# Output-store completion tracking in a hand-synchronised adaLN block kernel: per-buffer semaphores and a pair index passed to every engine's slot function

A Trainium2 kernel in raw Bass, reviewed for correctness before it was run.

## The reference

~~~python
import numpy as np
import jax
import jax.numpy as jnp
def _softmax(x, axis=-1):
    return jax.nn.softmax(x, axis=axis)
def _gelu(x):
    return jax.nn.gelu(x, approximate=True)
def _silu(x):
    return jax.nn.silu(x)
def _sigmoid(x):
    return jax.nn.sigmoid(x)
def _layernorm(x, axis=-1, eps=1e-05):
    m = jnp.mean(x, axis=axis, keepdims=True)
    v = jnp.var(x, axis=axis, keepdims=True)
    return (x - m) / jnp.sqrt(v + eps)
def _scatter_add(tgt, idx, src, axis=0):
    return tgt.at[idx].add(src)
def _segment_sum(src, seg, n):
    return jax.ops.segment_sum(src, seg, n)
kernel_name = 'mk_adaln_d1_jaxref_r8_7c14a1'
def setup_inputs(seed: int=0):
    np.random.seed(seed)
    _w = jnp.asarray
    def _L0_attn_setup():
        import jax, jax.numpy as jnp
        import numpy as np
        DIM, SSM, RNN = (128, 64, 128)
        key = jax.random.key(seed)
        ks = jax.random.split(key, 16)
        s = 0.02
        B, N = (8, 256)
        return {'x': jax.random.normal(ks[0], (B, N, DIM), jnp.float32), 'A': jax.random.normal(ks[1], (SSM, SSM), jnp.float32) * s, 'Bw': jax.random.normal(ks[2], (SSM, DIM), jnp.float32) * s, 'Bb': jnp.zeros((SSM,), jnp.float32), 'Cw': jax.random.normal(ks[3], (DIM, SSM), jnp.float32) * s, 'Cb': jnp.zeros((DIM,), jnp.float32), 'Dw': jax.random.normal(ks[4], (DIM, DIM), jnp.float32) * s, 'Db': jnp.zeros((DIM,), jnp.float32), 'W_ih': jax.random.normal(ks[5], (3 * RNN, DIM), jnp.float32) * s, 'b_ih': jnp.zeros((3 * RNN,), jnp.float32), 'W_hh': jax.random.normal(ks[6], (3 * RNN, RNN), jnp.float32) * s, 'b_hh': jnp.zeros((3 * RNN,), jnp.float32), 'proj_w': jax.random.normal(ks[7], (DIM, RNN), jnp.float32) * s, 'proj_b': jnp.zeros((DIM,), jnp.float32), 'gate_w': jax.random.normal(ks[8], (2, DIM), jnp.float32) * s, 'gate_b': jnp.zeros((2,), jnp.float32)}
    _L0_attn_in = _L0_attn_setup()
    def _L0_ffn_setup():
        import jax, jax.numpy as jnp
        import numpy as np
        B, S, H, E, DFF = (4, 512, 128, 8, 512)
        key = jax.random.key(seed)
        k0, k1, k2, k3 = jax.random.split(key, 4)
        hidden_states = jax.random.normal(k0, (B, S, H), dtype=jnp.float32)
        gate_w = jax.random.normal(k1, (E, H), dtype=jnp.float32) * 0.02
        w1 = jax.random.normal(k2, (E, H, DFF), dtype=jnp.float32) * 0.02
        b1 = jnp.zeros((E, DFF), dtype=jnp.float32)
        w2 = jax.random.normal(k3, (E, DFF, H), dtype=jnp.float32) * 0.02
        b2 = jnp.zeros((E, H), dtype=jnp.float32)
        return {'hidden_states': hidden_states, 'gate_w': gate_w, 'w1': w1, 'b1': b1, 'w2': w2, 'b2': b2}
    _L0_ffn_in = _L0_ffn_setup()
    _L0_c = _w((lambda *s: np.random.randn(*s).astype(np.float32) * 0.05)(8, 128))
    _L0_wmod = _w((lambda *s: np.random.randn(*s).astype(np.float32) * 0.05)(128, 6 * 128) * 128 ** (-0.5))
    _d = {'L0_attn_x': _L0_attn_in['x'], 'L0_attn_A': _L0_attn_in['A'], 'L0_attn_Bw': _L0_attn_in['Bw'], 'L0_attn_Bb': _L0_attn_in['Bb'], 'L0_attn_Cw': _L0_attn_in['Cw'], 'L0_attn_Cb': _L0_attn_in['Cb'], 'L0_attn_Dw': _L0_attn_in['Dw'], 'L0_attn_Db': _L0_attn_in['Db'], 'L0_attn_W_ih': _L0_attn_in['W_ih'], 'L0_attn_b_ih': _L0_attn_in['b_ih'], 'L0_attn_W_hh': _L0_attn_in['W_hh'], 'L0_attn_b_hh': _L0_attn_in['b_hh'], 'L0_attn_proj_w': _L0_attn_in['proj_w'], 'L0_attn_proj_b': _L0_attn_in['proj_b'], 'L0_attn_gate_w': _L0_attn_in['gate_w'], 'L0_attn_gate_b': _L0_attn_in['gate_b'], 'L0_ffn_gate_w': _L0_ffn_in['gate_w'], 'L0_ffn_w1': _L0_ffn_in['w1'], 'L0_ffn_b1': _L0_ffn_in['b1'], 'L0_ffn_w2': _L0_ffn_in['w2'], 'L0_ffn_b2': _L0_ffn_in['b2'], 'L0_c': _L0_c, 'L0_wmod': _L0_wmod}
    _x0 = _d['L0_attn_x']
    _d['L0_attn_x'] = jax.random.normal(jax.random.fold_in(jax.random.key(seed), 1), (8, 512, 128), dtype=_x0.dtype)
    del _x0
    return _d
def reference(L0_attn_x, L0_attn_A, L0_attn_Bw, L0_attn_Bb, L0_attn_Cw, L0_attn_Cb, L0_attn_Dw, L0_attn_Db, L0_attn_W_ih, L0_attn_b_ih, L0_attn_W_hh, L0_attn_b_hh, L0_attn_proj_w, L0_attn_proj_b, L0_attn_gate_w, L0_attn_gate_b, L0_ffn_gate_w, L0_ffn_w1, L0_ffn_b1, L0_ffn_w2, L0_ffn_b2, L0_c, L0_wmod):
    def _L0_attn_ref(x, A, Bw, Bb, Cw, Cb, Dw, Db, W_ih, b_ih, W_hh, b_hh, proj_w, proj_b, gate_w, gate_b):
        import jax, jax.numpy as jnp
        import numpy as np
        DIM, SSM, RNN = (128, 64, 128)
        B, N, D = x.shape
        R = W_hh.shape[1]
        bx = jnp.einsum('bnd,sd->bns', x, Bw) + Bb
        dx = jnp.einsum('bnd,ed->bne', x, Dw) + Db
        gx = jax.nn.sigmoid(jnp.einsum('bnd,gd->bng', x, gate_w) + gate_b)
        ih = jnp.einsum('bnd,rd->bnr', x, W_ih) + b_ih
        bx_t = jnp.swapaxes(bx, 0, 1)
        dx_t = jnp.swapaxes(dx, 0, 1)
        gx_t = jnp.swapaxes(gx, 0, 1)
        ih_t = jnp.swapaxes(ih, 0, 1)
        h_ssm0 = jnp.zeros((B, A.shape[0]), x.dtype)
        h_rnn0 = jnp.zeros((B, R), x.dtype)
        def step(carry, inp):
            h_ssm, h_rnn = carry
            bxt, dxt, gxt, iht = inp
            h_ssm = jax.nn.silu(h_ssm @ A.T + bxt)
            y_ssm = h_ssm @ Cw.T + Cb + dxt
            hh = h_rnn @ W_hh.T + b_hh
            i_r, i_z, i_n = jnp.split(iht, 3, axis=-1)
            h_r, h_z, h_n = jnp.split(hh, 3, axis=-1)
            r = jax.nn.sigmoid(i_r + h_r)
            z = jax.nn.sigmoid(i_z + h_z)
            n = jnp.tanh(i_n + r * h_n)
            h_rnn = (1.0 - z) * n + z * h_rnn
            y_rnn = h_rnn @ proj_w.T + proj_b
            fused = gxt[:, :1] * y_ssm + gxt[:, 1:2] * y_rnn
            return ((h_ssm, h_rnn), fused)
        _, out = jax.lax.scan(step, (h_ssm0, h_rnn0), (bx_t, dx_t, gx_t, ih_t))
        return jnp.swapaxes(out, 0, 1)
    def _L0_ffn_ref(hidden_states, gate_w, w1, b1, w2, b2):
        import jax, jax.numpy as jnp
        import numpy as np
        B, S, H, E, DFF = (4, 512, 128, 8, 512)
        b, s, h = hidden_states.shape
        x = hidden_states.reshape(-1, h)
        gate_logits = x @ gate_w.T
        gate_probs = jax.nn.softmax(gate_logits, axis=-1)
        expert_idx = jnp.argmax(gate_probs, axis=-1)
        expert_w = jnp.take_along_axis(gate_probs, expert_idx[:, None], axis=1)[:, 0]
        out = jnp.zeros_like(x)
        n_experts = w1.shape[0]
        for e in range(n_experts):
            ye = jax.nn.relu(x @ w1[e] + b1[e]) @ w2[e] + b2[e]
            sel = (expert_idx == e)[:, None]
            out = out + jnp.where(sel, ye * expert_w[:, None], 0.0)
        return out.reshape(b, s, h)
    x = L0_attn_x
    mod = (_silu(L0_c) @ L0_wmod).reshape(L0_c.shape[0], 6, 1, -1)
    sa, ca, ga, sb, cb, gb = (mod[:, 0], mod[:, 1], mod[:, 2], mod[:, 3], mod[:, 4], mod[:, 5])
    ga = (2 * (ga >= 0) - 1) * jnp.maximum(jnp.abs(ga), 0.25)
    gb = (2 * (gb >= 0) - 1) * jnp.maximum(jnp.abs(gb), 0.25)
    h = _layernorm(x, axis=-1) * (1 + ca) + sa
    x = x + ga * _L0_attn_ref(h, L0_attn_A, L0_attn_Bw, L0_attn_Bb, L0_attn_Cw, L0_attn_Cb, L0_attn_Dw, L0_attn_Db, L0_attn_W_ih, L0_attn_b_ih, L0_attn_W_hh, L0_attn_b_hh, L0_attn_proj_w, L0_attn_proj_b, L0_attn_gate_w, L0_attn_gate_b)
    h = _layernorm(x, axis=-1) * (1 + cb) + sb
    x = x + gb * _L0_ffn_ref(h, L0_ffn_gate_w, L0_ffn_w1, L0_ffn_b1, L0_ffn_w2, L0_ffn_b2)
    return x
_drawn_inputs = setup_inputs
def setup_inputs(seed=0):
    import zlib
    import numpy as np
    out = dict(_drawn_inputs(seed))
    spreads = {'L0_attn_Bb': (0.0, 0.8),
     'L0_attn_Cb': (0.0, 0.571),
     'L0_attn_Db': (0.0, 0.614),
     'L0_attn_b_ih': (0.0, 0.8),
     'L0_attn_b_hh': (0.0, 0.8),
     'L0_attn_proj_b': (0.0, 0.582),
     'L0_attn_gate_b': (0.0, 0.8),
     'L0_ffn_b1': (0.0, 0.8),
     'L0_ffn_b2': (0.0, 0.8)}
    factors = {'L0_attn_A': 8.0,
     'L0_attn_Bw': 8.0,
     'L0_attn_Cw': 8.0,
     'L0_attn_W_ih': 8.0,
     'L0_attn_W_hh': 8.0,
     'L0_attn_proj_w': 8.0,
     'L0_attn_gate_w': 8.0,
     'L0_ffn_gate_w': 8.0,
     'L0_ffn_w1': 8.0,
     'L0_ffn_w2': 8.0}
    for name, (base, spread) in spreads.items():
        noise = np.random.default_rng([zlib.crc32(name.encode()), seed]).standard_normal(out[name].shape)
        drawn = base * np.exp(spread * noise) if base else spread * noise
        out[name] = jnp.asarray(drawn.astype(out[name].dtype))
    for name, factor in factors.items():
        out[name] = (out[name] * factor).astype(out[name].dtype)
    return out
~~~

## The kernel before

This version failed with a semaphore race:

~~~text
SemaphoreRace: Pool (I-257) waits for semaphore $167 stored >= 16, which can be met by SP (I-62) (incremented it to 16) and also by SP (I-64) (incremented it to 32): on hardware the wait may pass after either.
~~~

~~~python
import concourse.bass as bass
from concourse import mybir
from contextlib import ExitStack
F32 = mybir.dt.float32
BF16 = mybir.dt.bfloat16
ALU = mybir.AluOpType
ACT = mybir.ActivationFunctionType
AX = mybir.AxisListType
P = 128
B = 8
T = 16
NT = 32
SSM = 64
E = 8
FC = 4
EPS = 1e-5
STEP_COLS = 3 * B
KB = 9
W_HH, W_IH, W_B, W_DG = 0, 3 * P, 6 * P, 7 * P
W_PROJ = W_DG + P + 2
W_ROUTE = W_PROJ + P
W_MOD = W_ROUTE + E
W_ALL = W_MOD + 6 * P
BI_GATE, BI_OUT = 0, P
BI_B2 = BI_OUT + 2 * P + 2
BI_ALL = BI_B2 + E * P
C_ID, C_SCORE = 0, P
C_ALL = C_SCORE + E
K_IND, K_ONES, K_MASK = 0, T * STEP_COLS, T * STEP_COLS + P
K_ALL = K_MASK + 3
Y_S, Y_G, Y_R = 0, P, P + 2
FFN0 = 12
LOOP_FIRST, LOOP_TURNS = 4, 13
def adaln_kernel(nc, x, silu_in, weights, ssm_weights, w1, b1, w2, col_bias, bias_a, bias_b,
                 bias_const, const, out):
    ctx = ExitStack()
    with ctx:
        def sb(name, shape, dt=F32):
            return ctx.enter_context(nc.sbuf_tensor(name, shape, dt))
        def bank(name):
            return ctx.enter_context(nc.psum_tensor(name, [P, 512], F32))
        def sem(name):
            return ctx.enter_context(nc.semaphore(name))
        x_sb = sb("x_sb", [P, NT * P])
        w_sb = sb("w_sb", [P, W_ALL])
        ws_sb = sb("ws_sb", [SSM, SSM + P])
        w1_sb = sb("w1_sb", [P, E * FC * P])
        w2_sb = sb("w2_sb", [P, E * FC * P])
        b1_sb = sb("b1_sb", [P, E * FC])
        cb_sb = sb("cb_sb", [P, 3])
        const_sb = sb("const_sb", [P, C_ALL])
        ba_sb = sb("ba_sb", [KB, BI_ALL])
        bb_sb = sb("bb_sb", [KB, BI_ALL])
        bc_sb = sb("bc_sb", [KB, K_ALL])
        part_f = sb("part_f", [KB, BI_ALL])
        part_b = sb("part_b", [KB, BI_ALL], BF16)
        bias_bf = sb("bias_bf", [KB, BI_ALL], BF16)
        ind_bf = sb("ind_bf", [KB, T * STEP_COLS], BF16)
        ones_bf = sb("ones_bf", [KB, P], BF16)
        ct_sb = sb("ct_sb", [P, B])
        ct_sig = sb("ct_sig", [P, B])
        ct_tok = sb("ct_tok", [P, P])
        mod = sb("mod", [P, 6 * P])
        mod_a = sb("mod_a", [P, 2 * P])
        mod_s = sb("mod_s", [P, 2 * P])
        h_hist = sb("h_hist", [P, 2, P])
        s_hist = sb("s_hist", [SSM, 2, P])
        in_sb = sb("in_sb", [P, 2, P])
        sig_sb = sb("sig_sb", [P, 2, STEP_COLS])
        a1_sb = sb("a1_sb", [P, 2, B])
        a2_sb = sb("a2_sb", [P, 2, B])
        zh_sb = sb("zh_sb", [P, 2, B])
        n_sb = sb("n_sb", [P, 2, B])
        v_sb = sb("v_sb", [P, 2, B])
        eps = sb("eps", [P, 1])
        half = sb("half", [P, 1])
        st1 = sb("st1", [P, 6])
        ve1 = sb("ve1", [P, 1])
        ve2 = sb("ve2", [P, 1])
        mv1 = sb("mv1", [P, 2])
        rs1 = sb("rs1", [P, 1])
        xn1 = sb("xn1", [P, P])
        xc1 = sb("xc1", [P, P])
        h1 = sb("h1", [P, P])
        h1T = sb("h1T", [P, 2, P])
        g_sb = sb("g_sb", [P, 2])
        yr_sb = sb("yr_sb", [P, P])
        mix = sb("mix", [P, P])
        mixg = sb("mixg", [P, P])
        x1_sb = sb("x1_sb", [P, 2, P])
        st2 = sb("st2", [P, 6])
        mv2 = sb("mv2", [P, 2])
        rs2 = sb("rs2", [P, 1])
        xn2 = sb("xn2", [P, P])
        xc2 = sb("xc2", [P, P])
        h2 = sb("h2", [P, P])
        h2T = sb("h2T", [P, 2, P])
        lmax = sb("lmax", [P, 1])
        ld = sb("ld", [P, E])
        sp = sb("sp", [P, E])
        sn = sb("sn", [P, E])
        rn = sb("rn", [P, E])
        ex = sb("ex", [P, E])
        esum = sb("esum", [P, 1])
        prob = sb("prob", [P, 1])
        score = sb("score", [P, E])
        top = sb("top", [P, 1])
        sel = sb("sel", [P, 2, E])
        hid_a = sb("hid_a", [P, 2, P])
        hid_b = sb("hid_b", [P, 2, P])
        acc = sb("acc", [P, 2, P])
        accg = sb("accg", [P, P])
        o_sb = sb("o_sb", [P, 2, P])
        gate_bank = [bank("gate_bank0"), bank("gate_bank1")]
        hn_bank = bank("hn_bank")
        hid_bank = [bank("hid_bank_a"), bank("hid_bank_b")]
        y_bank = [bank("y_bank0"), bank("y_bank1")]
        work = bank("work")
        c_loaded, s_loaded, m_loaded = sem("c_loaded"), sem("s_loaded"), sem("m_loaded")
        x0_loaded, w_loaded, x_loaded = sem("x0_loaded"), sem("w_loaded"), sem("x_loaded")
        w1_loaded, w2_loaded = sem("w1_loaded"), sem("w2_loaded")
        bias_step, bias_ready = sem("bias_step"), sem("bias_ready")
        ct_sig_done, ct_done, ct_ready = sem("ct_sig_done"), sem("ct_done"), sem("ct_ready")
        mod_filled, mod_copied, mod_step, mod_ready = (
            sem("mod_filled"), sem("mod_copied"), sem("mod_step"), sem("mod_ready"))
        state_zeroed, half_set = sem("state_zeroed"), sem("half_set")
        rz_ready, hn_ready, sig_ready = sem("rz_ready"), sem("hn_ready"), sem("sig_ready")
        a1_done, a2_ready, hs_ready, zh_done = sem("a1_done"), sem("a2_ready"), sem("hs_ready"), sem("zh_done")
        tanh_ready, v_done, h_ready = sem("tanh_ready"), sem("v_done"), sem("h_ready")
        ve1_done, ve2_done, rs1_ready, rs2_ready = sem("ve1_done"), sem("ve2_done"), sem("rs1_ready"), sem("rs2_ready")
        ln1_step, ln1_ready, h1_step, h1_ready = sem("ln1_step"), sem("ln1_ready"), sem("h1_step"), sem("h1_ready")
        h1T_filled, h1T_ready, in_filled, in_ready = (
            sem("h1T_filled"), sem("h1T_ready"), sem("in_filled"), sem("in_ready"))
        y_filled, gates_ready, yr_ready, mix_ready = (
            sem("y_filled"), sem("gates_ready"), sem("yr_ready"), sem("mix_ready"))
        mixg_done, x1_ready, ln2_step, ln2_ready = sem("mixg_done"), sem("x1_ready"), sem("ln2_step"), sem("ln2_ready")
        h2_step, h2_ready, h2T_filled, h2T_ready = sem("h2_step"), sem("h2_ready"), sem("h2T_filled"), sem("h2T_ready")
        logits_filled, lmax_done, ld_ready, sp_ready = (
            sem("logits_filled"), sem("lmax_done"), sem("ld_ready"), sem("sp_ready"))
        route_step, sel_ready = sem("route_step"), sem("sel_ready")
        w1a_ready, w1b_ready, relu_a_ready, relu_b_ready = (
            sem("w1a_ready"), sem("w1b_ready"), sem("relu_a_ready"), sem("relu_b_ready"))
        w2_done, acc_done, accg_done, o_ready, stored = (
            sem("w2_done"), sem("acc_done"), sem("accg_done"), sem("o_ready"), sem("stored"))
        def ge(eng, s, n):
            if not isinstance(n, int) or n > 0:
                eng.wait_ge(s, n)
        def exists(tile):
            return not isinstance(tile, int) or 0 <= tile < NT
        def slots(eng, slot):
            for c in range(LOOP_FIRST):
                slot(c, c % 2)
            with eng.Fori(0, LOOP_TURNS) as i:
                for q in range(2):
                    slot(i * 2 + (LOOP_FIRST + q), q)
            for c in range(LOOP_FIRST + 2 * LOOP_TURNS, NT + 2):
                slot(c, c % 2)
        def ffn_steps(c, q, t, lag):
            n = t - FFN0 - lag
            back = 0
            while n < 0:
                n += T
                back += 1
            return c - 1 - back, (q + 1 + back) % 2, n
        def prev(q, t):
            return (q, (t - 1) * B) if t else (1 - q, (T - 1) * B)
        def gate_cols(t, g, n=1):
            return slice(t * STEP_COLS + g * B, t * STEP_COLS + (g + n) * B)
        def gate_tile(q, g):
            return gate_bank[q][:, 0:T * STEP_COLS].rearrange("p (t g b) -> p t g b", g=3, b=B)[:, :, g, :]
        mod_sa, mod_ca, mod_ga, mod_sb, mod_cb, mod_gb = (mod[:, k * P:(k + 1) * P] for k in range(6))
        ident = const_sb[:, C_ID:C_ID + P]
        ones_tok = ones_bf[:, :]
        block = ctx.enter_context(nc.Block())
        @block.sync
        def _(eng):
            eng.dma_start(ct_sb[:, :], silu_in[:, :]).then_inc(c_loaded, 16)
            eng.dma_start(x_sb[:, 0:P], x[:, 0:P]).then_inc(x0_loaded, 16)
            eng.dma_start(const_sb[:, :], const[:, :]).then_inc(s_loaded, 16)
            eng.dma_start(ws_sb[:, :], ssm_weights[:, :]).then_inc(s_loaded, 16)
            eng.dma_start(cb_sb[:, :], col_bias[:, :]).then_inc(s_loaded, 16)
            eng.dma_start(b1_sb[:, :], b1[:, :]).then_inc(s_loaded, 16)
            eng.dma_start(x_sb[:, P:], x[:, P:]).then_inc(x_loaded, 16)
            eng.dma_start(w1_sb[:, :], w1[:, :]).then_inc(w1_loaded, 16)
            eng.dma_start(w2_sb[:, :], w2[:, :]).then_inc(w2_loaded, 16)
            def slot(c, q):
                j = c - 2
                if exists(j):
                    ge(eng, o_ready, j + 1)
                    if isinstance(j, int):
                        dst = out[:, j * P:(j + 1) * P]
                    else:
                        dst = out[:, bass.ds(j * P, P)]
                    eng.dma_start(dst, o_sb[:, q, :]).then_inc(stored, 16)
            slots(eng, slot)
            eng.wait_ge(stored, 16 * NT)
        @block.gpsimd
        def _(eng):
            eng.memset(h_hist[:, 1, (T - 1) * B:], 0.0).then_inc(state_zeroed, 1)
            eng.memset(s_hist[:, 1, (T - 1) * B:], 0.0).then_inc(state_zeroed, 1)
            eng.memset(half[:, :], -0.5).then_inc(half_set, 1)
            eng.memset(eps[:, :], EPS).then_inc(half_set, 1)
            eng.wait_ge(half_set, 2)
            def rstd(j, mv, ve, rs, step, ve_done, rs_ready):
                ge(eng, step, 2 * j + 2)
                nc.gpsimd.tensor_tensor(ve[:, :], mv[:, 1:2], eps[:, :], ALU.add).then_inc(ve_done, 1)
                ge(eng, ve_done, j + 1)
                nc.gpsimd.tensor_tensor(rs[:, :], ve[:, :], half[:, :], ALU.pow).then_inc(rs_ready, 1)
            def pre(j):
                rstd(j, mv1, ve1, rs1, ln1_step, ve1_done, rs1_ready)
                if isinstance(j, int) and j == 0:
                    eng.wait_ge(mod_ready, 1)
                ge(eng, ln1_ready, j + 1)
                ge(eng, h1T_filled, j)
                nc.gpsimd.tensor_tensor(xc1[:, :], xn1[:, :], mod_ca, ALU.mult).then_inc(h1_step, 1)
                ge(eng, h1_step, j + 1)
                nc.gpsimd.tensor_tensor(h1[:, :], xc1[:, :], mod_sa, ALU.add).then_inc(h1_ready, 1)
            def slot(c, q):
                if exists(c + 1):
                    pre(c + 1)
                j = c - 1
                if exists(j):
                    ge(eng, mix_ready, j + 1)
                    nc.gpsimd.tensor_tensor(mixg[:, :], mix[:, :], mod_ga, ALU.mult).then_inc(mixg_done, 1)
                    ge(eng, mixg_done, j + 1)
                    xs = x_sb[:, j * P:(j + 1) * P] if isinstance(j, int) else x_sb[:, bass.ds(j * P, P)]
                    nc.gpsimd.tensor_tensor(x1_sb[:, 1 - q, :], mixg[:, :], xs, ALU.add).then_inc(x1_ready, 1)
                    rstd(j, mv2, ve2, rs2, ln2_step, ve2_done, rs2_ready)
                    ge(eng, ln2_ready, j + 1)
                    nc.gpsimd.tensor_tensor(xc2[:, :], xn2[:, :], mod_cb, ALU.mult).then_inc(h2_step, 1)
                    ge(eng, h2_step, j + 1)
                    nc.gpsimd.tensor_tensor(h2[:, :], xc2[:, :], mod_sb, ALU.add).then_inc(h2_ready, 1)
                j = c - 2
                if exists(j):
                    ge(eng, acc_done, E * (j + 1))
                    nc.gpsimd.tensor_tensor(accg[:, :], acc[:, q, :], mod_gb, ALU.mult).then_inc(accg_done, 1)
                    ge(eng, accg_done, j + 1)
                    ge(eng, stored, 16 * (j - 1))
                    nc.gpsimd.tensor_tensor(o_sb[:, q, :], accg[:, :], x1_sb[:, q, :], ALU.add).then_inc(o_ready, 1)
            pre(0)
            slots(eng, slot)
        @block.scalar
        def _(eng):
            eng.dma_start(w_sb[:, W_MOD:], weights[:, W_MOD:]).then_inc(m_loaded, 16)
            eng.dma_start(ba_sb[:, :], bias_a[:, :]).then_inc(w_loaded, 16)
            eng.dma_start(bb_sb[:, :], bias_b[:, :]).then_inc(w_loaded, 16)
            eng.dma_start(bc_sb[:, :], bias_const[:, :]).then_inc(w_loaded, 16)
            eng.dma_start(w_sb[:, 0:W_MOD], weights[:, 0:W_MOD]).then_inc(w_loaded, 16)
            eng.wait_ge(c_loaded, 16)
            nc.scalar.activation(ct_sig[:, :], ct_sb[:, :], ACT.Sigmoid).then_inc(ct_sig_done, 1)
            for k in range(2):
                eng.wait_ge(mod_filled, k + 1)
                nc.scalar.copy(mod[:, k * 3 * P:(k + 1) * 3 * P], gate_bank[k][:, 0:3 * P]).then_inc(mod_copied, 1)
            def pre_transposed(j, q):
                ge(eng, h1T_filled, j + 1)
                nc.scalar.copy(h1T[:, q, :], work[:, 0:P]).then_inc(h1T_ready, 1)
            def pre_input(j, q):
                ge(eng, in_filled, j + 1)
                nc.scalar.activation(in_sb[:, q, :], work[:, 0:P], ACT.Identity,
                                     bias=cb_sb[:, 0:1]).then_inc(in_ready, 1)
            def slot(c, q):
                for t in range(T):
                    g = c * T + t
                    if exists(c):
                        ge(eng, rz_ready, g + 1)
                        nc.scalar.activation(sig_sb[:, t % 2, :], gate_bank[q][:, gate_cols(t, 0, 3)],
                                             ACT.Sigmoid).then_inc(sig_ready, 1)
                    j, jq, s = ffn_steps(c, q, t, 1)
                    if exists(j):
                        ge(eng, w1a_ready, j * T + s + 1)
                        ge(eng, w2_done, j * T + s - 1)
                        u = s // 2 * FC + s % 2 * 2
                        nc.scalar.activation(hid_a[:, s % 2, :], hid_bank[0][:, 0:P], ACT.Relu,
                                             bias=b1_sb[:, u:u + 1]).then_inc(relu_a_ready, 1)
                    if exists(c + 1):
                        if t == 6:
                            pre_transposed(c + 1, 1 - q)
                        if t == 8:
                            pre_input(c + 1, 1 - q)
                    j = c - 1
                    if exists(j):
                        if t == 2:
                            ge(eng, y_filled, j + 1)
                            nc.scalar.activation(g_sb[:, :], work[:, Y_G:Y_G + 2], ACT.Sigmoid).then_inc(gates_ready, 1)
                            ge(eng, gates_ready, j + 1)
                            nc.scalar.activation(yr_sb[:, :], work[:, Y_R:Y_R + P], ACT.Copy,
                                                 scale=g_sb[:, 1:2]).then_inc(yr_ready, 1)
                        if t == 11:
                            ge(eng, h2T_filled, j + 1)
                            nc.scalar.copy(h2T[:, 1 - q, :], work[:, 0:P]).then_inc(h2T_ready, 1)
                        if t == 14:
                            ge(eng, ld_ready, j + 1)
                            ge(eng, sel_ready, j)
                            nc.scalar.activation(sp[:, :], ld[:, :], ACT.Sigmoid).then_inc(sp_ready, 1)
                            nc.scalar.activation(sn[:, :], ld[:, :], ACT.Sigmoid, scale=-1.0).then_inc(sp_ready, 1)
                    if exists(c):
                        ge(eng, a2_ready, g + 1)
                        nc.scalar.activation(n_sb[:, t % 2, :], a2_sb[:, t % 2, :], ACT.Tanh).then_inc(tanh_ready, 1)
            pre_transposed(0, 0)
            pre_input(0, 0)
            slots(eng, slot)
        @block.vector
        def _(eng):
            eng.wait_ge(ct_sig_done, 1)
            nc.vector.tensor_tensor(ct_sig[:, :], ct_sig[:, :], ct_sb[:, :], ALU.mult).then_inc(ct_done, 1)
            eng.wait_ge(ct_done, 1)
            nc.vector.tensor_copy(ct_tok[:, :].rearrange("p (t b) -> p t b", b=B),
                                  ct_sig[:, :].unsqueeze(1).to_broadcast([P, T, B])).then_inc(ct_ready, 1)
            def layer_norm(j, xs, st, mv, rs, xn, step, rs_ready, ready, part):
                if part == 0:
                    nc.vector.bn_stats(st[:, :], xs).then_inc(step, 1)
                if part == 1:
                    if isinstance(j, int):
                        ge(eng, step, 2 * j + 1)
                    nc.vector.bn_aggr(mv[:, :], st[:, :]).then_inc(step, 1)
                if part == 2:
                    ge(eng, rs_ready, j + 1)
                    nc.vector.tensor_scalar(xn[:, :], xs, mv[:, 0:1], rs[:, 0:1],
                                            ALU.subtract, ALU.mult).then_inc(ready, 1)
            def pre(j, part):
                xs = x_sb[:, j * P:(j + 1) * P] if isinstance(j, int) else x_sb[:, bass.ds(j * P, P)]
                if part == 2:
                    ge(eng, h1_step, j)
                layer_norm(j, xs, st1, mv1, rs1, xn1, ln1_step, rs1_ready, ln1_ready, part)
            eng.wait_ge(x0_loaded, 16)
            for part in range(3):
                pre(0, part)
            eng.wait_ge(mod_copied, 2)
            pair = mod[:, :].rearrange("p (s k n) -> p s k n", k=3, n=P)
            ma = mod_a[:, :].rearrange("p (s n) -> p s n", n=P)
            ms = mod_s[:, :].rearrange("p (s n) -> p s n", n=P)
            nc.vector.tensor_scalar(pair[:, :, 1, :], pair[:, :, 1, :], 1.0, None, ALU.add).then_inc(mod_step, 1)
            nc.vector.tensor_scalar(ms, pair[:, :, 2, :], 0.0, 2.0, ALU.is_ge, ALU.mult).then_inc(mod_step, 1)
            nc.vector.scalar_tensor_tensor(out=ma, in0=pair[:, :, 2, :], scalar=-1.0, in1=pair[:, :, 2, :],
                                           op0=ALU.mult, op1=ALU.max).then_inc(mod_step, 1)
            eng.wait_ge(mod_step, 3)
            nc.vector.tensor_scalar(ma, ma, 0.25, None, ALU.max).then_inc(mod_step, 1)
            eng.wait_ge(mod_step, 4)
            nc.vector.scalar_tensor_tensor(out=pair[:, :, 2, :], in0=ms, scalar=-1.0, in1=ma,
                                           op0=ALU.add, op1=ALU.mult).then_inc(mod_ready, 1)
            eng.wait_ge(w_loaded, 64)
            n = 0
            def step(ins):
                nonlocal n
                n += 1
                ins.then_inc(bias_step, 1)
                eng.wait_ge(bias_step, n)
            step(nc.vector.tensor_tensor(part_f[:, :], ba_sb[:, :], bb_sb[:, :], ALU.add))
            for k in range(3):
                mask = bc_sb[:, K_MASK + k:K_MASK + k + 1]
                step(nc.vector.tensor_copy(part_b[:, :], part_f[:, :]))
                if k == 0:
                    step(nc.vector.tensor_scalar(bias_bf[:, :], part_b[:, :], mask, None, ALU.mult))
                else:
                    step(nc.vector.scalar_tensor_tensor(out=bias_bf[:, :], in0=part_b[:, :], scalar=mask,
                                                        in1=bias_bf[:, :], op0=ALU.mult, op1=ALU.add))
                if k < 2:
                    step(nc.vector.tensor_tensor(part_f[:, :], part_f[:, :], part_b[:, :], ALU.subtract))
            step(nc.vector.tensor_copy(ind_bf[:, :], bc_sb[:, K_IND:K_IND + T * STEP_COLS]))
            nc.vector.tensor_copy(ones_bf[:, :], bc_sb[:, K_ONES:K_ONES + P]).then_inc(bias_ready, 1)
            eng.wait_ge(s_loaded, 64)
            eng.wait_ge(x_loaded, 16)
            eng.wait_ge(state_zeroed, 2)
            def route(j, jq, t):
                if t == 13:
                    ge(eng, logits_filled, j + 1)
                    nc.vector.reduce_max(lmax[:, :], work[:, 0:E], AX.X).then_inc(lmax_done, 1)
                    ge(eng, lmax_done, j + 1)
                    nc.vector.tensor_scalar(ld[:, :], work[:, 0:E], lmax[:, 0:1], None,
                                            ALU.subtract).then_inc(ld_ready, 1)
                if t == 14:
                    ge(eng, ld_ready, j + 1)
                    nc.vector.scalar_tensor_tensor(out=score[:, :], in0=ld[:, :], scalar=0.0,
                                                   in1=const_sb[:, C_SCORE:C_SCORE + E],
                                                   op0=ALU.is_ge, op1=ALU.mult).then_inc(route_step, 1)
                    ge(eng, route_step, 6 * j + 1)
                    nc.vector.reduce_max(top[:, :], score[:, :], AX.X).then_inc(route_step, 1)
                if t == 15:
                    ge(eng, sp_ready, 2 * j + 2)
                    nc.vector.reciprocal(rn[:, :], sn[:, :]).then_inc(route_step, 1)
                    ge(eng, route_step, 6 * j + 3)
                    nc.vector.tensor_tensor(ex[:, :], sp[:, :], rn[:, :], ALU.mult).then_inc(route_step, 1)
                    ge(eng, route_step, 6 * j + 4)
                    nc.vector.reduce_sum(esum[:, :], ex[:, :], AX.X).then_inc(route_step, 1)
                    ge(eng, route_step, 6 * j + 5)
                    nc.vector.reciprocal(prob[:, :], esum[:, :]).then_inc(route_step, 1)
                    ge(eng, route_step, 6 * j + 6)
                    nc.vector.tensor_scalar(sel[:, jq, :], score[:, :], top[:, 0:1], prob[:, 0:1],
                                            ALU.is_equal, ALU.mult).then_inc(sel_ready, 1)
            def slot(c, q):
                for t in range(T):
                    g = c * T + t
                    pq, pc = prev(q, t)
                    k = t % 2
                    cols = slice(t * B, (t + 1) * B)
                    if exists(c):
                        ge(eng, sig_ready, g + 1)
                        ge(eng, hn_ready, g + 1)
                        if t == 0:
                            ge(eng, in_ready, c + 1)
                        nc.vector.scalar_tensor_tensor(out=a1_sb[:, k, :], in0=hn_bank[:, 0:B],
                                                       scalar=cb_sb[:, 1:2], in1=sig_sb[:, k, 0:B],
                                                       op0=ALU.add, op1=ALU.mult).then_inc(a1_done, 1)
                        ge(eng, a1_done, g + 1)
                        nc.vector.tensor_tensor(a2_sb[:, k, :], a1_sb[:, k, :], in_sb[:, q, cols],
                                                ALU.add).then_inc(a2_ready, 1)
                        nc.vector.tensor_tensor(s_hist[:, q, cols], gate_bank[q][0:SSM, gate_cols(t, 2)],
                                                sig_sb[0:SSM, k, 2 * B:3 * B], ALU.mult).then_inc(hs_ready, 1)
                        ge(eng, h_ready, g)
                        if not isinstance(c, int):
                            if t == 1:
                                ge(eng, ln1_step, 2 * c + 3)
                            if t == 6:
                                ge(eng, ln2_step, 2 * c - 1)
                        nc.vector.tensor_tensor(zh_sb[:, k, :], sig_sb[:, k, B:2 * B],
                                                h_hist[:, pq, pc:pc + B], ALU.mult).then_inc(zh_done, 1)
                    j, jq, s = ffn_steps(c, q, t, 1)
                    if exists(j):
                        ge(eng, w1b_ready, j * T + s + 1)
                        ge(eng, w2_done, j * T + s - 1)
                        u = s // 2 * FC + s % 2 * 2 + 1
                        nc.vector.tensor_scalar(hid_b[:, s % 2, :], hid_bank[1][:, 0:P], b1_sb[:, u:u + 1], 0.0,
                                                ALU.add, ALU.max).then_inc(relu_b_ready, 1)
                    j, jq, s = ffn_steps(c, q, t, 4)
                    if exists(j) and s % 2 == 0:
                        e = s // 2
                        ge(eng, w2_done, j * T + 2 * e + 2)
                        if e == 0:
                            ge(eng, sel_ready, j + 1)
                            ge(eng, o_ready, j - 1)
                            nc.vector.tensor_scalar(acc[:, jq, :], y_bank[0][:, 0:P], sel[:, jq, 0:1], None,
                                                    ALU.mult).then_inc(acc_done, 1)
                        else:
                            ge(eng, acc_done, E * j + e)
                            nc.vector.scalar_tensor_tensor(out=acc[:, jq, :], in0=y_bank[e % 2][:, 0:P],
                                                           scalar=sel[:, jq, e:e + 1], in1=acc[:, jq, :],
                                                           op0=ALU.mult, op1=ALU.add).then_inc(acc_done, 1)
                    if exists(c + 1) and t in (0, 1, 3):
                        pre(c + 1, min(t, 2))
                    j = c - 1
                    if exists(j):
                        if t == 3:
                            ge(eng, yr_ready, j + 1)
                            ge(eng, mixg_done, j)
                            nc.vector.scalar_tensor_tensor(out=mix[:, :], in0=work[:, Y_S:Y_S + P],
                                                           scalar=g_sb[:, 0:1], in1=yr_sb[:, :],
                                                           op0=ALU.mult, op1=ALU.add).then_inc(mix_ready, 1)
                        if t in (5, 6, 8):
                            if t == 5:
                                ge(eng, x1_ready, j + 1)
                            if t == 8:
                                ge(eng, h2_step, j)
                            layer_norm(j, x1_sb[:, 1 - q, :], st2, mv2, rs2, xn2, ln2_step, rs2_ready, ln2_ready, min(t - 5, 2))
                        if t >= 13:
                            route(j, 1 - q, t)
                    if exists(c):
                        ge(eng, tanh_ready, g + 1)
                        nc.vector.scalar_tensor_tensor(out=v_sb[:, k, :], in0=sig_sb[:, k, B:2 * B], scalar=-1.0,
                                                       in1=n_sb[:, k, :], op0=ALU.add, op1=ALU.mult).then_inc(v_done, 1)
                        ge(eng, zh_done, g + 1)
                        ge(eng, v_done, g + 1)
                        nc.vector.tensor_tensor(h_hist[:, q, cols], zh_sb[:, k, :], v_sb[:, k, :],
                                                ALU.subtract).then_inc(h_ready, 1)
            slots(eng, slot)
        @block.tensor
        def _(eng):
            mm = nc.tensor.matmul
            eng.wait_ge(ct_ready, 1)
            eng.wait_ge(m_loaded, 16)
            for k in range(2):
                mm(gate_bank[k][:, 0:3 * P], ct_tok[:, :], w_sb[:, W_MOD + k * 3 * P:W_MOD + (k + 1) * 3 * P],
                   start=True, stop=True).then_inc(mod_filled, 1)
            def pre(j, q, part):
                if part == 0:
                    ge(eng, h1_ready, j + 1)
                    nc.tensor.transpose(work[:, 0:P], h1[:, :], ident).then_inc(h1T_filled, 1)
                if part == 1:
                    ge(eng, h1T_ready, j + 1)
                    mm(work[:, 0:P], w_sb[:, W_IH + 2 * P:W_IH + 3 * P], h1T[:, q, :],
                       start=True, stop=True).then_inc(in_filled, 1)
                if part == 2:
                    mm(gate_bank[q][:, 0:T * STEP_COLS], bias_bf[:, BI_GATE:BI_GATE + P], ind_bf[:, :],
                       start=True, stop=True, skip_group_check=True)
                if part in (3, 4, 5):
                    g = part - 3
                    w = (W_IH, W_IH + P, W_B)[g]
                    mm(gate_tile(q, g), w_sb[:, w:w + P], h1T[:, q, :],
                       start=False, stop=True, skip_group_check=True)
            eng.wait_ge(s_loaded, 64)
            pre(0, 0, 0)
            eng.wait_ge(w_loaded, 64)
            eng.wait_ge(bias_ready, 1)
            eng.wait_ge(mod_copied, 2)
            for part in range(1, 6):
                pre(0, 0, part)
            eng.wait_ge(state_zeroed, 2)
            def state_space(q, t, pq, pc):
                mm(gate_bank[q][0:SSM, gate_cols(t, 2)], ws_sb[:, 0:SSM], s_hist[:, pq, pc:pc + B],
                   start=False, stop=True, skip_group_check=True)
            state_space(0, 0, 1, (T - 1) * B)
            loaded = []
            def slot(c, q):
                for t in range(T):
                    g = c * T + t
                    pq, pc = prev(q, t)
                    if exists(c):
                        ge(eng, h_ready, g)
                        h = h_hist[:, pq, pc:pc + B]
                        mm(gate_bank[q][:, gate_cols(t, 0)], w_sb[:, W_HH:W_HH + P], h,
                           start=False, stop=True, skip_group_check=True)
                        mm(gate_bank[q][:, gate_cols(t, 1)], w_sb[:, W_HH + P:W_HH + 2 * P], h,
                           start=False, stop=True, skip_group_check=True).then_inc(rz_ready, 1)
                        mm(hn_bank[:, 0:B], w_sb[:, W_HH + 2 * P:W_HH + 3 * P], h,
                           start=True, stop=True).then_inc(hn_ready, 1)
                    j, jq, s = ffn_steps(c, q, t, 2)
                    if exists(j):
                        if not loaded:
                            eng.wait_ge(w2_loaded, 16)
                            loaded.append(1)
                        e = s // 2
                        y = y_bank[e % 2][:, 0:P]
                        if s % 2 == 0:
                            ge(eng, acc_done, E * j + e - 1)
                            mm(y, ones_tok, bias_bf[:, BI_B2 + e * P:BI_B2 + (e + 1) * P], start=True, stop=False)
                        u = (e * FC + s % 2 * 2) * P
                        ge(eng, relu_a_ready, j * T + s + 1)
                        mm(y, hid_a[:, s % 2, :], w2_sb[:, u:u + P], start=False, stop=False)
                        ge(eng, relu_b_ready, j * T + s + 1)
                        mm(y, hid_b[:, s % 2, :], w2_sb[:, u + P:u + 2 * P], start=False,
                           stop=s % 2 == 1).then_inc(w2_done, 1)
                    j = c - 1
                    if exists(j):
                        jq = 1 - q
                        if t == 0:
                            ge(eng, ld_ready, j)
                            mm(work[:, 0:2 * P + 2], ones_tok, bias_bf[:, BI_OUT:BI_OUT + 2 * P + 2],
                               start=True, stop=False)
                            mm(work[:, 0:P + 2], h1T[:, jq, :], w_sb[:, W_DG:W_DG + P + 2], start=False, stop=False)
                        if t == 1:
                            mm(work[:, Y_R:Y_R + P], h_hist[:, jq, :], w_sb[:, W_PROJ:W_PROJ + P],
                               start=False, stop=False)
                            mm(work[:, Y_S:Y_S + P], s_hist[:, jq, :], ws_sb[:, SSM:SSM + P],
                               start=False, stop=True).then_inc(y_filled, 1)
                        if t == 10:
                            ge(eng, h2_ready, j + 1)
                            if exists(c + 1):
                                ge(eng, in_ready, c + 2)
                            nc.tensor.transpose(work[:, 0:P], h2[:, :], ident).then_inc(h2T_filled, 1)
                        if t == 12:
                            ge(eng, h2T_ready, j + 1)
                            mm(work[:, 0:E], h2T[:, jq, :], w_sb[:, W_ROUTE:W_ROUTE + E],
                               start=True, stop=True).then_inc(logits_filled, 1)
                    if exists(c + 1):
                        if t == 5:
                            ge(eng, mix_ready, c)
                            pre(c + 1, 1 - q, 0)
                        if 7 <= t <= 11:
                            pre(c + 1, 1 - q, t - 6)
                    nt = t + 1
                    recur = exists(c) and (nt < T or exists(c + 1))
                    if recur:
                        ge(eng, hs_ready, g + 1)
                    j, jq, s = ffn_steps(c, q, t, 0)
                    if exists(j):
                        if len(loaded) < 2 and not loaded:
                            eng.wait_ge(w1_loaded, 16)
                        if s == 0:
                            ge(eng, h2T_ready, j + 1)
                        u = (s // 2 * FC + s % 2 * 2) * P
                        ge(eng, relu_a_ready, j * T + s)
                        mm(hid_bank[0][:, 0:P], w1_sb[:, u:u + P], h2T[:, jq, :],
                           start=True, stop=True).then_inc(w1a_ready, 1)
                    if recur:
                        state_space(q if nt < T else 1 - q, nt % T, q, t * B)
                    if exists(j):
                        ge(eng, relu_b_ready, j * T + s)
                        mm(hid_bank[1][:, 0:P], w1_sb[:, u + P:u + 2 * P], h2T[:, jq, :],
                           start=True, stop=True).then_inc(w1b_ready, 1)
            slots(eng, slot)
def kernel(**inputs):
    import numpy as np
    import concourse.bacc as bacc
    from concourse.bass_utils import run_bass_kernel_spmd
    a = {k.removeprefix("L0_"): np.asarray(v) for k, v in inputs.items()}
    f32 = np.float32
    def zeros(*shape):
        return np.zeros(shape, f32)
    x = a["attn_x"].reshape(B, NT, T, P).transpose(2, 0, 1, 3).reshape(P, NT * P)
    bw = zeros(P, P)
    bw[:, 0:SSM] = a["attn_Bw"].T
    weights = np.concatenate([a["attn_W_hh"].T, a["attn_W_ih"].T, bw, a["attn_Dw"].T, a["attn_gate_w"].T,
                              a["attn_proj_w"].T, a["ffn_gate_w"].T, a["wmod"]], axis=1)
    ssm_weights = np.concatenate([a["attn_A"].T, a["attn_Cw"].T], axis=1)
    w1 = a["ffn_w1"].transpose(1, 0, 2).reshape(P, E * FC * P)
    w2 = a["ffn_w2"].reshape(E, FC, P, P).transpose(2, 0, 1, 3).reshape(P, E * FC * P)
    b1 = a["ffn_b1"].reshape(E * FC, P).T
    col_bias = np.stack([a["attn_b_ih"][2 * P:], a["attn_b_hh"][2 * P:], zeros(P)], axis=1)
    def rows(gates, out_row, b2):
        r = zeros(3, BI_ALL)
        r[:, BI_GATE:BI_GATE + P] = gates
        r[:, BI_OUT:BI_OUT + 2 * P + 2] = out_row
        r[:, BI_B2:] = b2
        return np.concatenate([r, r, r], axis=0)
    bb = zeros(P)
    bb[0:SSM] = a["attn_Bb"]
    bias_a = rows(np.stack([a["attn_b_ih"][0:P], a["attn_b_ih"][P:2 * P], bb]),
                  np.concatenate([a["attn_Cb"], a["attn_gate_b"], a["attn_proj_b"]]), a["ffn_b2"].reshape(-1))
    bias_b = rows(np.stack([a["attn_b_hh"][0:P], a["attn_b_hh"][P:2 * P], zeros(P)]),
                  np.concatenate([a["attn_Db"], zeros(2), zeros(P)]), zeros(E * P))
    bias_const = zeros(KB, K_ALL)
    for part in range(3):
        for g in range(3):
            row = 3 * part + g
            bias_const[row, K_IND:K_ONES].reshape(T, 3, B)[:, g, :] = 1.0
            bias_const[row, K_MASK + part] = 1.0
        bias_const[3 * part, K_ONES:K_ONES + P] = 1.0
    const = zeros(P, C_ALL)
    const[:, C_ID:C_ID + P] = np.eye(P, dtype=f32)
    const[:, C_SCORE:C_SCORE + E] = np.arange(E, 0, -1, dtype=f32)
    arrays = dict(x=x, silu_in=a["c"].T, weights=weights, ssm_weights=ssm_weights, w1=w1, b1=b1, w2=w2,
                  col_bias=col_bias, bias_a=bias_a, bias_b=bias_b, bias_const=bias_const, const=const)
    nc = bacc.Bacc("TRN2", target_bir_lowering=False, num_devices=1)
    feeds, args = {}, []
    for name, array in arrays.items():
        array = np.ascontiguousarray(array)
        feeds[f"in_{name}"] = array
        args.append(nc.dram_tensor(f"in_{name}", array.shape, mybir.dt.from_np(array.dtype),
                                   kind="ExternalInput").ap())
    args.append(nc.dram_tensor("out_0", (P, NT * P), F32, kind="ExternalOutput").ap())
    adaln_kernel(nc, *args)
    r = run_bass_kernel_spmd(nc, [feeds], core_ids=[0])
    o = np.asarray(r.results[0]["out_0"]).reshape(T, B, NT, P)
    return np.ascontiguousarray(o.transpose(1, 2, 0, 3).reshape(B, NT * T, P))
~~~

## The change

The kernel runs 32 tiles through a pipeline of slots: layer norm, the recurrent mixer, and a routed FFN. Slots 4 to 29 sit in a hardware loop that handles two slots per turn. This version gives each half of the double-buffered output tile `o_sb` its own store semaphore, `stored[0]` and `stored[1]`. Pool then waits for exactly the store that last read the half it is about to overwrite. `slots` now passes each slot its pair number, so that the wait value can be formed from the loop counter without a division.

~~~diff
--- before.py
+++ after.py
@@ -140,22 +140,23 @@
         route_step, sel_ready = sem("route_step"), sem("sel_ready")
         w1a_ready, w1b_ready, relu_a_ready, relu_b_ready = (
             sem("w1a_ready"), sem("w1b_ready"), sem("relu_a_ready"), sem("relu_b_ready"))
         w2_done, acc_done, accg_done, o_ready, stored = (
-            sem("w2_done"), sem("acc_done"), sem("accg_done"), sem("o_ready"), sem("stored"))
+            sem("w2_done"), sem("acc_done"), sem("accg_done"), sem("o_ready"),
+            [sem("stored0"), sem("stored1")])
         def ge(eng, s, n):
             if not isinstance(n, int) or n > 0:
                 eng.wait_ge(s, n)
         def exists(tile):
             return not isinstance(tile, int) or 0 <= tile < NT
         def slots(eng, slot):
             for c in range(LOOP_FIRST):
-                slot(c, c % 2)
+                slot(c, c % 2, c // 2)
             with eng.Fori(0, LOOP_TURNS) as i:
                 for q in range(2):
-                    slot(i * 2 + (LOOP_FIRST + q), q)
+                    slot(i * 2 + (LOOP_FIRST + q), q, i + LOOP_FIRST // 2)
             for c in range(LOOP_FIRST + 2 * LOOP_TURNS, NT + 2):
-                slot(c, c % 2)
+                slot(c, c % 2, c // 2)
         def ffn_steps(c, q, t, lag):
             n = t - FFN0 - lag
             back = 0
             while n < 0:
@@ -182,19 +183,20 @@
             eng.dma_start(b1_sb[:, :], b1[:, :]).then_inc(s_loaded, 16)
             eng.dma_start(x_sb[:, P:], x[:, P:]).then_inc(x_loaded, 16)
             eng.dma_start(w1_sb[:, :], w1[:, :]).then_inc(w1_loaded, 16)
             eng.dma_start(w2_sb[:, :], w2[:, :]).then_inc(w2_loaded, 16)
-            def slot(c, q):
+            def slot(c, q, pair):
                 j = c - 2
                 if exists(j):
                     ge(eng, o_ready, j + 1)
                     if isinstance(j, int):
                         dst = out[:, j * P:(j + 1) * P]
                     else:
                         dst = out[:, bass.ds(j * P, P)]
-                    eng.dma_start(dst, o_sb[:, q, :]).then_inc(stored, 16)
+                    eng.dma_start(dst, o_sb[:, q, :]).then_inc(stored[q], 16)
             slots(eng, slot)
-            eng.wait_ge(stored, 16 * NT)
+            for q in range(2):
+                eng.wait_ge(stored[q], 16 * NT // 2)
         @block.gpsimd
         def _(eng):
             eng.memset(h_hist[:, 1, (T - 1) * B:], 0.0).then_inc(state_zeroed, 1)
             eng.memset(s_hist[:, 1, (T - 1) * B:], 0.0).then_inc(state_zeroed, 1)
@@ -214,9 +216,9 @@
                 ge(eng, h1T_filled, j)
                 nc.gpsimd.tensor_tensor(xc1[:, :], xn1[:, :], mod_ca, ALU.mult).then_inc(h1_step, 1)
                 ge(eng, h1_step, j + 1)
                 nc.gpsimd.tensor_tensor(h1[:, :], xc1[:, :], mod_sa, ALU.add).then_inc(h1_ready, 1)
-            def slot(c, q):
+            def slot(c, q, pair):
                 if exists(c + 1):
                     pre(c + 1)
                 j = c - 1
                 if exists(j):
@@ -234,9 +236,9 @@
                 if exists(j):
                     ge(eng, acc_done, E * (j + 1))
                     nc.gpsimd.tensor_tensor(accg[:, :], acc[:, q, :], mod_gb, ALU.mult).then_inc(accg_done, 1)
                     ge(eng, accg_done, j + 1)
-                    ge(eng, stored, 16 * (j - 1))
+                    ge(eng, stored[q], pair * 16 - 16)
                     nc.gpsimd.tensor_tensor(o_sb[:, q, :], accg[:, :], x1_sb[:, q, :], ALU.add).then_inc(o_ready, 1)
             pre(0)
             slots(eng, slot)
         @block.scalar
@@ -257,9 +259,9 @@
             def pre_input(j, q):
                 ge(eng, in_filled, j + 1)
                 nc.scalar.activation(in_sb[:, q, :], work[:, 0:P], ACT.Identity,
                                      bias=cb_sb[:, 0:1]).then_inc(in_ready, 1)
-            def slot(c, q):
+            def slot(c, q, pair):
                 for t in range(T):
                     g = c * T + t
                     if exists(c):
                         ge(eng, rz_ready, g + 1)
@@ -386,9 +388,9 @@
                     nc.vector.reciprocal(prob[:, :], esum[:, :]).then_inc(route_step, 1)
                     ge(eng, route_step, 6 * j + 6)
                     nc.vector.tensor_scalar(sel[:, jq, :], score[:, :], top[:, 0:1], prob[:, 0:1],
                                             ALU.is_equal, ALU.mult).then_inc(sel_ready, 1)
-            def slot(c, q):
+            def slot(c, q, pair):
                 for t in range(T):
                     g = c * T + t
                     pq, pc = prev(q, t)
                     k = t % 2
@@ -498,9 +500,9 @@
                 mm(gate_bank[q][0:SSM, gate_cols(t, 2)], ws_sb[:, 0:SSM], s_hist[:, pq, pc:pc + B],
                    start=False, stop=True, skip_group_check=True)
             state_space(0, 0, 1, (T - 1) * B)
             loaded = []
-            def slot(c, q):
+            def slot(c, q, pair):
                 for t in range(T):
                     g = c * T + t
                     pq, pc = prev(q, t)
                     if exists(c):
~~~

## The check

The check is the build for the chip, then a run in the instruction-level simulator with its race detector on. The run must end, and the outputs must be finite and agree with the reference within bounds. The ways it can end:

A. it passes
B. a data race: two accesses to the same memory (SBUF, PSUM or DRAM) that nothing orders, a PSUM bank conflict among them
C. a semaphore race: a wait that different increments can meet, or an increment or clear that is not ordered with a wait and can change what the wait sees
D. deadlock or hang: instructions wait on each other for ever, whether the build finds the cycle, the simulator stops, or the run times out
E. NaN or inf turns up in an output or on the way
F. wrong values: finite, but they differ from the reference by more than the check allows
G. a read of memory that was never written or still holds another tile's data, or an access out of bounds
H. the build refuses the kernel: no space, an operand or instruction that the hardware rules do not allow, or a check of the builder such as low-precision accumulation
I. the chip stops the program with an error

## The review, before the run

**Store semaphores.** The earlier race came from one semaphore counting two stores in flight. The Trainium skill's page "DMA: Bandwidth & Descriptors" asks for one semaphore per in-flight slot, and the change does that.
- SP increments `stored[q]` at slot c for tile j = c-2, which has parity q.
- Before tile j, that parity has had j//2 = pair-1 stores. `ge(eng, stored[q], pair * 16 - 16)` asks for exactly these.
- c=2,3: pair=1 gives 0, so no wait is emitted and the halves are fresh.
- c=4: i=0, pair=2 gives 16, which is tile 0's store.
- c=29: i=12, pair=14 gives 208, or 13 stores, tiles 1 to 25 odd; j=27.
- c=30: pair=15 gives 224, or 14 stores, tiles 0 to 26 even.
- c=33: pair=16 gives 240, so tile 29 has been stored.

**Can another increment meet the wait?** Tile j's store waits for `o_ready` >= j+1. Pool raises that only after its own wait on `stored[q]`, so each semaphore has one store outstanding. The final waits of `16 * NT // 2` = 256 need all 16 stores of each parity.

**Plumbing.** All five `slot` definitions take `pair`, and all three calls in `slots` pass it. In the vector block the parameter shadows the outer `pair` view of `mod`, which `slot` does not use. The loop expression has the same form as other register waits. One extra semaphore makes 69, within the 256 on the core, of which some are reserved.

**Other DMA semaphores.** `s_loaded` and `w_loaded` each take four DMAs, and every waiter asks for 64. The other load semaphores take one DMA each. Every compute semaphore has a single producing engine.

**Buffer reuse.**
- `acc[jq]`: DVE waits for `o_ready` >= j-1, so Pool has read tile j-2.
- `x1_sb`: Pool rewrites it after its own read; DVE's reads are closed by `ln2_ready`.
- `hid_a`/`hid_b`: `w2_done` >= j*T+s-1 covers step s-2.
- `y_bank`: `acc_done` >= E*j+e-1 covers the previous user of that bank.
- `work`: closed in turn by `mix_ready`, `h1T_ready`, `in_ready`, `h2T_ready` and `ld_ready`.

**Loop variants.** In the loop the `bn_aggr` waits move earlier, to `ln1_step` >= 2c+3 at t=1 and `ln2_step` >= 2c-1 at t=6. These equal 2j+1 for tiles c+1 and c-1. Both `bn_stats` calls were issued one step before, so the waits are sufficient and cannot hang.

**Tail, the place of least trust.** The earlier run stopped at a Pool wait that first appears at c=4, so the tail may never have been exercised. At c=32 `exists(c)` is false, and PE skips `ge(eng, h_ready, g)`. It still reads all of `h_hist[:, 1, :]` and `s_hist[:, 1, :]` at t=1.
- At t=0 PE waits for `relu_b_ready` >= 30*16+4 = 484.
- DVE makes that increment in its own slot 32, t=0, after the last state writes of slot 31.
- The order therefore holds if a later DVE completion covers earlier ones. The Trainium skill's page "PSUM — Partial Sum Buffer" calls that queue strict FIFO.
- Slot 1 already relies on the same rule for ACT. PE rewrites `work` at t=0, after ACT's `pre_input` read, with only later ACT increments between them.

At c=31 and 32 the h2 transpose drops its `in_ready` wait, but `h2_ready` follows `mix_ready`, so the bank's readers are done. The last `acc_done` is 256 at c=33, t=14, as Pool requires. No cycle was found.

**Numerics.** Biases go through three bf16 parts, which keeps nearly all fp32 bits. The GRU update is `zh - (z-1)*n`. The first-argmax rule uses descending scores, and exp is sig(ld)/sig(-ld) with ld <= 0. All match the reference. A router near-tie is the remaining small risk.

Chances: A 0.81, B 0.06, C 0.04, D 0.02, E 0.01, F 0.03, G 0.01, H 0.01, I 0.01.
Forecast: A.

## The result

The version failed with a data race.

~~~text
RaceCondition: Single-core race (core 0)
WRITE(accg) without proper synchronization with prior op READ(accg) which is Pool instruction #391, but this WRITE is only synchronized with Pool instructions through #390.
Prior Instruction I-366 :  PL TensorTensor wait:S[stored0]>=240 out=[dt.float32@o_sb_set:[[256, 128], [1, 128]]] in=[dt.float32@accg_set:[[128, 128], [1, 128]], dt.float32@x1_sb_set:[[256, 128], [1, 128]]] op=AluOpType.add  update:S[o_ready]++1
Current Instruction I-368 :  PL TensorTensor wait:S[acc_done]>=256 out=[dt.float32@accg_set:[[128, 128], [1, 128]]] in=[dt.float32@acc_set+128:[[256, 128], [1, 128]], dt.float32@mod_set+640:[[768, 128], [1, 128]]] op=AluOpType.mult  update:S[accg_done]++1
~~~

## The repair

A later version passed the same check. Against the failing version:

~~~diff
--- before.py
+++ after.py
@@ -235,6 +235,7 @@
                 j = c - 2
                 if exists(j):
                     ge(eng, acc_done, E * (j + 1))
+                    ge(eng, o_ready, j)
                     nc.gpsimd.tensor_tensor(accg[:, :], acc[:, q, :], mod_gb, ALU.mult).then_inc(accg_done, 1)
                     ge(eng, accg_done, j + 1)
                     ge(eng, stored[q], pair * 16 - 16)
~~~

## Why

**The two instructions.** The tool's waits place both in unrolled slots.
- The prior read waits for `S[stored0]>=240`. From `pair * 16 - 16`, that gives pair = 16, so c is 32 or 33. `stored[0]` means q = 0, so c = 32 and j = c-2 = 30. This is the add that forms `o_sb` from `accg` and `x1_sb` for tile 30.
- The current write waits for `S[acc_done]>=256`. From `E * (j + 1)`, that gives j = 31 and c = 33. Its inputs agree: `acc_set+128` is `acc[:, 1, :]`, and `mod_set+640` is `mod_gb`. This is the multiply that writes `accg` for tile 31.

`accg` is a single [P, P] buffer, and every tile's multiply overwrites it. The multiply must therefore come after the previous tile's add has finished reading. Both run on Pool, but the checker does not take Pool's program order as proof of completion. It wants a wait that covers the add.

**Why no wait covers it.** In slot 33, Pool has almost nothing to do. `exists(c + 1)` asks for tile 34 and `exists(c - 1)` for tile 32, and both are false. Only the `j = c - 2` part remains, and its one wait before the multiply is `ge(eng, acc_done, E * (j + 1))`.

That wait is on DVE's count. DVE's own link back to Pool's adds is `ge(eng, o_ready, j - 1)` before the first accumulation. At j = 31 it asks for 30, which is the add of tile 29. Tile 30's add raises `o_ready` to 31. SP waits for 31 before it stores tile 30, but nothing leads from that wait to Pool's write, and the Pool signals that DVE and PE wait for in slot 32 are raised before that add.

Pool's last wait on itself is `ge(eng, accg_done, j + 1)` in slot 32, which covers the multiply just before that add. This fits the message: the write is synchronized through #390 and the read is #391.

**Why earlier slots are clean.** They are covered by accident.
- Up to c = 30, `pre(c + 1)` issues a Pool instruction and waits for its `ve1_done`. That instruction is later than the previous slot's add, so its completion covers the add.
- At c = 31 and 32 there is no `pre`, but the `j = c - 1` part issues a multiply and waits for `mixg_done`.
- Only at c = 33 are both absent.

**The change is not the cause.** The multiply and its single wait are the same in the version before. The old `ge(eng, stored, 16 * (j - 1))` also stood after the multiply. By the code, the gap was already there. The earlier version stopped at its semaphore race, so no run shows this directly. The new store semaphores and the `pair` argument play no part, except that the run now reached slot 33.

**The repair.** `ge(eng, o_ready, j)` before the multiply asks that tile j-1's add be complete. At j = 31 it waits for 31, exactly the missing increment. At j = 0 no wait is emitted. Only Pool raises `o_ready`, and the increment comes from an earlier Pool instruction, so no cycle arises. In the other slots the wait adds nothing new.

This is a cure, since it states the order that the buffer needs. The repair is this one line, and the version with it passed, so the check found no further fault.

## On a chip

Probably the chip would give the right result, though no chip run is shown. The Trainium skill's page "GPSIMD Engine Reference" says that each core serves its own 16 partitions and starts the next instruction when it finishes its share of the last; the add and the multiply touch `accg` on the same partitions, so the cross-core hazard described there does not arise. In the code, eight more DVE accumulations also lie between `acc_done` at 248, which tile 30's multiply waits for, and 256, which makes the distance in time long unless Pool runs late, but does not order the multiply after the add.

## The review in hindsight

The review chose A and gave B a chance of 0.06. It named the tail as the place of least trust, which was right, but its account there orders PE against DVE and does not list Pool's own instructions. Its list under "Buffer reuse" goes through `acc`, `x1_sb`, `hid_a`/`hid_b`, `y_bank` and `work`, and never mentions `accg`, a single buffer in the very Pool block that the change edits.

Two of its own lines held the numbers. "`acc[jq]`: DVE waits for `o_ready` >= j-1, so Pool has read tile j-2" shows that this link carries Pool's progress into `acc_done` only up to two tiles back. "The last `acc_done` is 256 at c=33, t=14, as Pool requires" stops at asking whether the wait can be met, not what it orders.

For `x1_sb` it wrote "Pool rewrites it after its own read". That takes program order on one engine as enough. The conclusion held there because the `mixg_done` wait stands just before the rewrite, which the review did not say. With `accg` there is no such wait in slot 33.

Writing out Pool's instructions for c = 32 and c = 33 would have shown the add followed directly by the multiply, with only a DVE wait between them.

## What to carry to other kernels

For every single buffer that one engine rewrites each trip, find the wait that covers the previous trip's last read, even when reader and writer share an engine: in this run the checker did not accept Pool's program order alone. Check it again in the drain slots of a pipeline, where the conditional stages drop out and take with them waits that covered the buffer by accident. When a wait on another engine seems to close the order, count which trip of the first engine it really reaches back to. After one reported race is repaired, the stretch that the earlier run may never have reached needs the same audit.
